# Four-layer vision network: Toeplitz gating, window attention, moving averages, depthwise convolution

A Trainium2 kernel in Tile, and a series of changes to it. Each change is traced through the code, then its result is given.

The kernel takes eight images of 192 channels by 56 x 56 pixels through four layers, each with its own SBUF and PSUM pools, and hands images between layers through DRAM tiles such as `x1`, `x2` and `xd`. In the attention layer `layer1_norm` normalizes the image in groups of windows, `layer1_scores` projects queries, keys and values, forms scores in the PSUM tile `S` and takes the softmax in `es`, and `layer1_mix` transposes the shares, multiplies them by the values, projects and adds the result into the image. The string `plan` lists the kinds of step to be interleaved for each group, under a manual schedule that names PE, Activation, DVE and Pool. Waits between engines and the reuse of slots follow from the recorded accesses to the tiles.

## The inputs

The reference program's inputs, by name, type and shape:

~~~text
x: float32 [8, 56, 56, 192]
L0_conv_p_w: float32 [576, 192]
L0_conv_p_b: float32 [576]
L0_conv_q_w: float32 [576, 192]
L0_conv_q_b: float32 [576]
L0_conv_v_w: float32 [576, 192]
L0_conv_v_b: float32 [576]
L0_conv_o_w: float32 [192, 576]
L0_conv_o_b: float32 [192]
L0_conv_slope: float32 [1, 576]
L0_conv_t1_w0: float32 [32, 1]
L0_conv_t1_b0: float32 [32]
L0_conv_t1_ws: float32 [3, 32, 32]
L0_conv_t1_bs: float32 [3, 32]
L0_conv_t1_wo: float32 [576, 32]
L0_conv_t1_bo: float32 [576]
L0_conv_t2_w0: float32 [32, 1]
L0_conv_t2_b0: float32 [32]
L0_conv_t2_ws: float32 [3, 32, 32]
L0_conv_t2_bs: float32 [3, 32]
L0_conv_t2_wo: float32 [576, 32]
L0_conv_t2_bo: float32 [576]
L1_conv_gamma: float32 [192]
L1_conv_beta: float32 [192]
L1_conv_w_qkv: float32 [192, 576]
L1_conv_b_qkv: float32 [576]
L1_conv_rel_table: float32 [169, 6]
L1_conv_w_proj: float32 [192, 192]
L1_conv_b_proj: float32 [192]
L1_conv_mask_matrix: float32 [64, 49, 49]
L2_conv_W_in: float32 [192, 384]
L2_conv_b_in: float32 [384]
L2_conv_conv_w: float32 [384, 1, 3, 3]
L2_conv_ln_g: float32 [384]
L2_conv_ln_b: float32 [384]
L2_conv_W_out: float32 [384, 192]
L2_conv_b_out: float32 [192]
L3_conv_dw_kernel: float32 [7, 7, 1, 192]
L3_conv_dw_bias: float32 [192]
L3_conv_ln_gamma: float32 [192]
L3_conv_ln_beta: float32 [192]
L3_conv_w0: float32 [192, 768]
L3_conv_b0: float32 [768]
L3_conv_w1: float32 [768, 192]
L3_conv_b1: float32 [192]
L3_conv_gamma: float32 [192]
~~~

## The kernel

This version passes the check below. Parts that the changes do not touch are left out, as marked.

~~~python
from contextlib import ExitStack
import numpy as np
import concourse.bass as bass
import concourse.tile as tile
from concourse import mybir
from concourse.masks import make_identity
from concourse._compat import with_exitstack
F32 = mybir.dt.float32
AF = mybir.ActivationFunctionType
ALU = mybir.AluOpType
AX = mybir.AxisListType
PSUM = bass.MemoryType.PSUM
DRAM = bass.MemoryType.DRAM
B, H, W, C = 8, 56, 56, 192
NT = H * W
TT = 392
NTT = NT // TT
D1 = 576
DCH = [(0, 128), (128, 128), (256, 128), (384, 128), (512, 64)]
NSUB = D1 // 64
PASSES = [((0, 1), (0, 1, 2, 3)), ((2, 3), (4, 5, 6, 7)), ((4,), (8,))]
DPERM = [128 * c + 32 * (s % 4) + i for cs, ss in PASSES[:2] for s in ss for c in cs for i in range(32)]
DPERM += range(512, D1)
HEADS, HD, WN = 6, 32, 49
MOVES = (((0, 96, 0, 0), (96, 128, 64, 1)), ((96, 128, 64, 1), (0, 96, 0, 0)), ((0, 64, 0, 1), (64, 128, 0, 1)))
PW, GW = 64 + WN, 4 * (64 + WN)
XR = 12 * GW + 64 - WN
CPERM = [6 * (q // 2) + 2 * j + q % 2 for j in range(3) for q in range(64)]
_CHANNELS = {
# ... lines 30 to 35 left out
IN_ORDER = {mybir.EngineType.PE, mybir.EngineType.Activation, mybir.EngineType.DVE}
C2 = 384
EXP = 768
NPAIR = H // 2
NB = NPAIR + 3
WS = 64
QR = 56 * 64
OP = 2 * WS
BAND = 4 * OP
BL = BAND + OP
CG = 16
# ... lines 47 to 50 left out
NH = NT // 2
NTH = NH // TT
PH = NPAIR // 2
QT = [(h0, k, min(4, (28 - h0) // 2)) for h0 in range(0, 28, 8) for k in range(min(4, (28 - h0) // 2))]
QROW = {28 * s + h0 + nk * r + k: 28 * s + h0 + 2 * k + r for s in range(2) for h0, k, nk in QT for r in range(2)}
_VECS = [
# ... lines 57 to 62 left out
VOFF = {}
NV = 0
# ... lines 65 to 67 left out
def _reversed(ap):
    dims = [list(d) for d in ap.ap]
    step, num = dims[-1]
    return bass.AP(ap.tensor, ap.offset + (num - 1) * step, dims[:-1] + [[-step, num]])
@with_exitstack
def kernel_body(ctx: ExitStack, tc: tile.TileContext, a: dict, out: bass.AP):
    nc = tc.nc
    nimg = a["x"].shape[0]
    const = ctx.enter_context(tc.tile_pool(name="const", bufs=1))
    dram = ctx.enter_context(tc.tile_pool(name="dram", bufs=1, space=DRAM))
    def load_halves(pool, src, name):
        t = pool.tile([128, 3, NH], F32, name=name)
        for s in range(2):
            nc.sync.dma_start(
                t[64 * s:64 * s + 64], src.rearrange("(j p) n -> p j n", p=64)[:, :, s * NH:(s + 1) * NH]
            )
        return t
    def resident(name, eng=nc.sync, pool=const):
        t = pool.tile(list(a[name].shape), F32, name=name + "_sb", bufs=1)
        eng.dma_start(t, a[name])
        return t
    vecs = resident("vecs")
    gmath = resident("gmath")
    def vec(name, i=0, rows=128):
        o = VOFF[name] + i
        return vecs[0:rows, o:o + 1]
    ident = const.tile([128, 128], F32, name="ident")
    make_identity(nc, ident)
    eps5 = const.tile([128, 1], F32, name="eps5")
    nc.gpsimd.memset(eps5, 1e-5)
    eps6 = const.tile([128, 1], F32, name="eps6")
    nc.gpsimd.memset(eps6, 1e-6)
    lsb = const.tile([128, 3], F32, name="lsb")
# ... lines 101 to 103 left out
    coef = [dram.tile([NSUB, 111, 64], F32, name=f"coef{i}") for i in range(2)]
    none = dram.tile([QR], F32, name="none")
    left, right = (dram.tile([(nimg * W + 64) * NSUB, QR], F32, name=n) for n in ("left", "right"))
    qv_row = lambda b, s: (b * NSUB + s) * W
    toep_row = lambda s: nimg * NSUB * W + 64 * s
    x1 = [dram.tile([C, NT], F32, name=f"x1_{b}") for b in range(nimg)]
    bmask = dram.tile([8, 128, 3 * 4 * 2 * WN], F32, name="bmask")
    wgd = dram.tile([128, 3, 3 * C], F32, name="wgd")
    zd = [dram.tile([OP, C, NB], F32, name=f"zd{b}") for b in range(nimg)]
    yd = [dram.tile([OP, C, NPAIR], F32, name=f"yd{b}") for b in range(nimg)]
    x2 = [dram.tile([C, NT], F32, name=f"x2_{b}") for b in range(nimg)]
    pd = [dram.tile([128, C2, P2], F32, name=f"pd{b}") for b in range(nimg)]
    md = [dram.tile([2 * W, C2, NPAIR], F32, name=f"md{b}") for b in range(nimg)]
    xd = [dram.tile([128, 3, NH], F32, name=f"xd{b}") for b in range(nimg)]
    def gn_piece(st, x, t):
        for j in range(3):
            nc.vector.bn_stats(st[:, j, t], x[:, j, bass.ts(t, TT)])
    def gn_aggregate(st, mv):
        nc.vector.bn_aggr(mv, st.rearrange("p j t s -> p (j t s)"))
    def gn_finish(mv, sc, sh, pool, psum, ptag):
        n = mv.shape[1]
        def over_groups(v, name):
            if ptag == "mm":
                ps = psum.tile([128, 512], F32, name=name, tag="mm", bufs=3)
            elif ptag == "y":
                ps = psum.tile([128, TT], F32, name=name, tag="y")
            elif ptag == "gn":
                ps = psum.tile([128, 3], F32, name=name, tag="gn", bufs=1)
            else:
                ps = psum.tile([128, 2, 512], F32, name=name, tag=ptag)[:, 0]
            nc.tensor.matmul(ps[:, 0:n], gmath, v, start=True, stop=True)
            return ps[:, 0:n]
        mean = pool.tile([128, n], F32, name="gh_mean")
        nc.vector.tensor_copy(mean, over_groups(mv[:, :, 0], "gh_m"))
        d = pool.tile([128, n], F32, name="gh_d")
# ... lines 139 to 145 left out
    def run(steps):
        for _ in steps:
            pass
    def ln_pieces(st, yl, ns):
        for n in ns:
            nc.vector.bn_stats(st[:, n], yl[:, :, n])
    def ln_var(st, nch, pool):
        P, _, n, _ = st.shape
        new = lambda name: pool.tile([P, 2, PH], F32, name=name)[:, :, 0:n]
# ... lines 155 to 162 left out
    def ln_rows(mean, var, eps, pool):
        P, _, n = var.shape
        new = lambda name: pool.tile([P, 2, PH], F32, name=name)[:, :, 0:n]
# ... lines 166 to 170 left out
    def in_halves(st):
        return st.rearrange("p (s n) k -> p s n k", s=2)
    def toeplitz_rows(psum, pool, rows):
        pos = pool.tile([32, 111], F32, name="pos", bufs=1)
        nc.scalar.dma_start(pos, a["pos"])
        wsT = pool.tile([32, 2, 3, 32], F32, name="wsT", bufs=1)
        nc.scalar.dma_start(wsT, a["wsT"])
        woT = pool.tile([32, 2, D1], F32, name="woT", bufs=1)
        nc.scalar.dma_start(woT, a["woT"])
        so = VOFF["slope"]
        pw = pool.tile([128, 5, 56], F32, name="pw", bufs=1)
# ... lines 182 to 193 left out
        dec = pool.tile([128, 5, 111], F32, name="dec", bufs=1)
# ... lines 195 to 197 left out
        for i in range(2):
            m = f"m{i + 1}_"
            h = pool.tile([32, 111], F32, name=f"h{i}")
# ... lines 201 to 203 left out
        for l in range(3):
            yield
            for i in range(2):
                ps = psum.tile([128, 2, 512], F32, name="hps", tag="qv")
                nc.tensor.matmul(ps[0:32, 0, 0:111], wsT[:, i, l, :], hs[i], start=True, stop=True)
                hs[i] = pool.tile([32, 111], F32, name=f"h{i}")
# ... lines 210 to 212 left out
        cts = [pool.tile([111, D1], F32, name=f"ct{i}", bufs=1) for i in range(2)]
        for c, (d0, M) in enumerate(DCH):
            yield
            cos = []
            for i in range(2):
                ps = psum.tile([128, 2, 512], F32, name="aps", tag="qv")
                nc.tensor.matmul(ps[0:M, 0, 0:111], woT[:, i, d0:d0 + M], hs[i], start=True, stop=True)
                co = pool.tile([128, 111], F32, name=f"co{i}")
# ... lines 221 to 225 left out
            for i in range(2):
                ps = psum.tile([128, 2, 512], F32, name="cps0", tag="qv")
# ... lines 228 to 231 left out
        zero = pool.tile([128, QR // 128], F32, name="zero", bufs=1)
        nc.gpsimd.memset(zero, 0.0)
        nc.scalar.dma_start(none.rearrange("(p n) -> p n", p=128), zero)
        parts = [z[toep_row(0):].rearrange("(s k) n -> k s n", k=64) for z in (left, right)]
        def row(i, w0):
            nc.sync.dma_start(
                parts[i][QROW[w0] if i else w0], coef[i][:, 55 - w0:111 - w0].rearrange("s l d -> s (l d)")
            )
        def zeros(i, k):
            nc.sync.dma_start(parts[i][k], none.partition_broadcast(NSUB))
        rows += [lambda i=i, k=k: zeros(i, k) for i in range(2) for k in range(W, 64)]
        rows += [lambda i=i, w0=w0: row(i, w0) for i in range(2) for w0 in range(W)]
    def build_bias_mask(psum, pool, masks):
        rev = pool.tile([WN, WN], F32, name="rev", bufs=1)
        nc.gpsimd.dma_start(rev, a["rev49"])
        raw = pool.tile([WN, HEADS, WN], F32, name="raw", bufs=1)
# ... lines 248 to 255 left out
        bt = pool.tile([128, HEADS, WN], F32, name="bt", bufs=1)
        nc.vector.memset(bt, 0.0)
        bp = psum.tile([128, 2, 512], F32, name="bp", tag="qv")[0:WN, 0, 0:HEADS * WN]
# ... lines 259 to 263 left out
        def load(g):
            mk = pool.tile([128, 4, WN], F32, name="mk")
            nc.gpsimd.memset(mk, 0.0)
            for r in range(2):
                nc.gpsimd.dma_start(mk[64 * r:64 * r + WN], mask[g, r])
            mks.append(mk)
        def add(g):
            bm = pool.tile([128, 3, 2, 2, 2, WN], F32, name="bmt", bufs=1)
            for h in range(HEADS):
                nc.vector.tensor_tensor(
                    bm[:, h % 3, h // 3], mks[g].rearrange("p (z y) m -> p y z m", z=2),
                    bt[:, h:h + 1].unsqueeze(1).to_broadcast([128, 2, 2, WN]), ALU.add,
                )
            nc.gpsimd.dma_start(bmask[g], bm.rearrange("p a b y z m -> p (a b y z m)"))
        load(0)
        masks += [lambda g=g: (load(g + 1) if g < 7 else None, add(g)) for g in range(8)]
    def layer0_load(b, pool):
        x = pool.tile([128, 3, NH], F32, name="x0")
        nc.gpsimd.dma_start(x, a["xq"][b])
        return x
    def layer0_in(b, x, pool, psum):
        sc, sh = scsh[:, 0, b:b + 1], scsh[:, 1, b:b + 1]
        st = pool.tile([128, 3, NTH, 6], F32, name="gh_st")
# ... lines 287 to 290 left out
        mv = pool.tile([128, 2], F32, name="gh_mv")
# ... lines 292 to 294 left out
        of = [psum.tile([128, 2, 512], F32, name=n, tag="qv")[:, 0, 0:1] for n in ("gh_m", )]
        nc.tensor.matmul(of[0], gmath, mv[:, 0:1], start=True, stop=True)
        mean, d = (pool.tile([128, 1], F32, name=n) for n in ("gh_mean", "gh_d"))
# ... lines 298 to 303 left out
        of.append(psum.tile([128, 2, 512], F32, name="gh_v", tag="qv")[:, 0, 0:1])
# ... lines 305 to 314 left out
    def layer0_qv(b, x, pool, psum, w_qv, b_qv, between):
# ... lines 316 to 336 left out
        for i, (h0, k, nk) in enumerate(QT):
            if k == 0:
                qv = pool.tile([2 * W, 2, NSUB, 4, 64], F32, name="qv", bufs=2)
            for at, (s0, s1) in enumerate(((0, 5), (5, NSUB))):
                n = 64 * (s1 - s0)
                ps = [psum.tile([2 * W, 2, 512], F32, name=f"qv{s}", tag="qv") for s in range(2)]
# ... lines 343 to 349 left out
                acts = [pool.tile([2 * W, 2, 320], F32, name="act", bufs=8) for _ in range(2)]
# ... lines 351 to 362 left out
    def layer0_block(b, s, raws):
        raw = [raws.tile([128, QR], F32, name=n) for n in ("lt", "rt")]
# ... lines 365 to 371 left out
    def layer0_operand(copy, raw, name, bufs, d0, nu, pool):
        c = pool.tile([128, 2, 8, W], F32, name=name, bufs=bufs)
        copy(c[:, 0:nu], raw.rearrange("p (w u d) -> p u d w", u=nu, d=64 // nu)[:, :, d0:d0 + 8])
        return c
    def layer0_products(op, nu, lc, rc):
        for i in range(8):
            for u in range(nu):
                nc.tensor.matmul(op[64 * u:64 * u + W, i, :], lc[:, u, i], rc[:, u, i], start=True, stop=True)
    def layer0_gate(g, o, x, xn, pool, psum, w_p, w_o, fresh):
        def project(t, u):
            c = 2 * g + u
            ps = psum.tile([128, 2, 512], F32, name="pj", bufs=1)
            for j in range(3):
                for s in range(2):
                    nc.tensor.matmul(
                        ps[:, s, 0:TT], w_p[64 * s:64 * s + 64, j, 128 * c:128 * c + 128],
                        xn[64 * s:64 * s + 64, j, bass.ts(t, TT)], start=(j == 0), stop=(j == 2),
                    )
            return ps
        def silu(u, ps, pp):
            nc.scalar.activation(pp[:, u], ps[:, :, 0:TT], AF.Silu, bias=vec("p_b", 2 * g + u))
        def turn(t, s, pp):
            ot = psum.tile([128, 8, 128], F32, name="ot", bufs=1)
            for i in range(7):
                nc.tensor.transpose(
                    ot[:, i, 0:64 + W], o[:, :, H // 2 * s + 7 * t + i], ident[0:64 + W, 0:64 + W]
                )
            xs = pp[:, :, s].rearrange("p u (i w) -> p u i w", i=7)
            ot = ot.rearrange("p i (u w) -> p u i w", u=2)[:, :, 0:7, 0:W]
            nc.vector.tensor_tensor(xs, xs, ot, ALU.mult)
        def out(t, j, pp):
            y = psum.tile([128, TT], F32, name="y")
# ... lines 404 to 414 left out
        new = lambda: pool.tile([128, 2, 2, TT], F32, name="pp", bufs=1)
# ... lines 416 to 436 left out
    def layer0_gate_last(o, x, xn, pool, psum, w_p, w_o):
        c = 4
        d0, M = DCH[c]
        for t in range(0, NTH, 2):
            ps = psum.tile([128, 2, 512], F32, name="pj", bufs=1)
# ... lines 442 to 448 left out
            pp = pool.tile([128, 2, 2, TT], F32, name="pp", bufs=1)[:, 0]
            nc.scalar.activation(pp, ps[:, :, 0:TT], AF.Silu, bias=vec("p_b", c))
            yield
            ot = psum.tile([128, 2, 512], F32, name="ot", bufs=1)
# ... lines 453 to 459 left out
            for j in range(3):
                if j == 0:
                    ys = [psum.tile([128, TT], F32, name="y") for _ in range(2)]
                else:
                    both = psum.tile([128, 2, 512], F32, name="yl", tag=("pj", "ot")[j - 1], bufs=1)
# ... lines 465 to 481 left out
    def layer0_mix(pool, raws, psum, ops, w_p, w_o, loaded):
        def load(b):
            x = pool.tile([128, 3, NH], F32, name="x0")
            nc.sync.dma_start(x, a["x"][b])
            return x
        def store(b, x):
            for s in range(2):
                nc.sync.dma_start(
                    x1[b].rearrange("(j p) n -> p j n", p=64)[:, :, s * NH:(s + 1) * NH], x[64 * s:64 * s + 64]
                )
# ... lines 492 to 499 left out
        def stats(b, x):
            st = pool.tile([128, 3, NTH, 6], F32, name="gh_st")
# ... lines 502 to 513 left out
        blocks, rcs, lcs = [], [], []
        copies = (nc.vector.tensor_copy, nc.scalar.copy)
        def block(k):
            if k < nimg * NSUB:
                blocks.append(layer0_block(*divmod(k, NSUB), raws))
        def right_operand():
            i = len(rcs)
            if i < len(todo):
                b, s, d0, nu = todo[i]
                rcs.append(layer0_operand(copies[i % 2], blocks[b * NSUB + s][1], "rc", 2, d0, nu, pool))
        def left_operand():
            i = len(lcs)
            if i < len(todo):
                b, s, d0, nu = todo[i]
                k = b * NSUB + s
                lcs.append(layer0_operand(nc.gpsimd.tensor_copy, blocks[k][0], "lc", 2, d0, nu, pool))
                if i + 1 < len(todo) and todo[i + 1][1] != s:
                    block(k + 2)
        block(0), block(1)
        x = [load(0)]
# ... lines 534 to 537 left out
        os = [pool.tile([64 + W, 128, H], F32, name=f"o{k}", bufs=1) for k in range(2)]
        last = os[0][0:W, 64:128].rearrange("p d h -> p (d h)").rearrange("p (c r) -> p c r", c=128)
        for b in range(nimg):
            for p, (chunks, subs) in enumerate(PASSES):
                nu = len(chunks)
                if p == 0 and b:
                    first = layer0_gate_last(last, x[b - 1], xn, pool, psum, w_p, w_o)
                elif p:
                    gate = layer0_gate(
                        p - 1, os[p - 1], x[b], xn, pool, psum, w_p, w_o, (0,) if p == 1 else (0, 2)
                    )
                    next(gate)
# ... lines 550 to 552 left out
                if p == 2 and b + 1 < nimg:
                    x.append(load(b + 1))
                for i, at in enumerate(range(0, 64 // nu * len(subs), 8)):
                    layer0_products(ops[n % 2], nu, lcs[n], rcs[n])
# ... lines 557 to 567 left out
                    if p == 0 and i == 11:
                        xn = pool.tile([128, 3, NH], F32, name="xn0", bufs=1)
# ... lines 570 to 583 left out
    def layer1_weights(pool, psum):
        w_qkv = resident("w_qkv", nc.gpsimd, pool)
        w_proj = resident("w_proj", nc.gpsimd, pool)
        ones2 = pool.tile([128, 128], F32, name="ones2", bufs=1)
        nc.gpsimd.memset(ones2, 0.0)
# ... lines 589 to 591 left out
        bv = pool.tile([128, 2], F32, name="bv", bufs=1)
        for name, t, parts in (("bq", bq, ((0, 128), (128, 128), (256, 128))), ("bv", bv, ((384, 128), (512, 64)))):
            ps = psum.tile([128, 2, 512], F32, name="bias", tag="qv")[:, 0]
            o = VOFF[name]
            for m, (c0, n) in enumerate(parts):
                for j in range(3):
                    nc.tensor.matmul(
                        ps[0:n, m:m + 1], w_qkv[0:64, j, c0:c0 + n], vec("be1", j, 64), start=(j == 0), stop=(j == 2)
                    )
                nc.vector.tensor_tensor(t[0:n, m:m + 1], ps[0:n, m:m + 1], vecs[0:n, o + m:o + m + 1], ALU.add)
        nc.vector.tensor_scalar(bq, bq, HD ** -0.5, None, ALU.mult)
        yield
        ps = psum.tile([128, 2, 512], F32, name="bias", tag="qv")[:, 0]
        for s in range(2):
            for j in range(3):
                for m, n in enumerate((128, 64)):
                    nc.tensor.matmul(
                        ps[64 * s:64 * s + 64, j:j + 1], w_proj[0:n, m, 64 * j:64 * j + 64], bv[0:n, m:m + 1],
                        start=(m == 0), stop=(m == 1),
                    )
        o = VOFF["bpr"]
        nc.vector.tensor_tensor(bpr, ps[:, 0:3], vecs[:, o:o + 3], ALU.add)
        for j in range(3):
            nc.vector.tensor_scalar(w_qkv[:, j], w_qkv[:, j], vec("g1", j), None, ALU.mult)
        for c0, n in ((0, 96), (224, 96)):
            cs = slice(c0, c0 + n)
            nc.vector.tensor_scalar(w_qkv[:, :, cs], w_qkv[:, :, cs], HD ** -0.5, None, ALU.mult)
        for which in range(3):
            yield
            cs = slice(which * C, (which + 1) * C)
            ps = psum.tile([128, 2, 512], F32, name="wmean", tag="qv")[:, 0, 0:C]
            for j in range(3):
# ... lines 624 to 637 left out
    def layer1_image(pool):
        return pool.tile([128, 3, H // 2, W], F32, name="x1")
    def in_slots(xr, at):
        v = xr[:, at:at + GW]
        dims = [list(d) for d in v.ap]
        return bass.AP(v.tensor, v.offset, [dims[0], [PW, 4], [64, 2], [1, WN]])
    def in_pairs(z):
        return z.rearrange("p (k z t) -> p k z t", z=2, t=WN)
    def layer1_norm(b, x, pool, psum, consts, first=False):
        ones32, sel = consts[4:]
        xr = pool.tile([128, XR], F32, name="xr")
# ... lines 649 to 652 left out
        rs = pool.tile([128, TT], F32, name="rs1", bufs=1)
        msq = pool.tile([128, TT], F32, name="msq", bufs=1)
        yield xr
        sc, sh = scsh1[:, 0, b:b + 1], scsh1[:, 1, b:b + 1]
        def windows(g):
# ... lines 658 to 665 left out
            copies += [(last[:, :, :, 0:4], xg[:, :, :, 52:56]), (last[:, :, :, 4:7], xg[:, :, :, 0:3])]
            for n, (dst, src) in enumerate(copies):
                if first and n % 3 == 1:
                    nc.scalar.activation(dst, src, AF.Identity, bias=sh, scale=sc)
                else:
                    eng = nc.vector if first and n % 3 == 2 else nc.gpsimd
                    eng.tensor_scalar(dst, src, sc, sh, ALU.mult, ALU.add)
                if n % 2:
                    yield
# ... lines 675 to 681 left out
        def finish(rows):
            nc.vector.tensor_scalar(rs[rows], rs[rows], 0.0, 1e-5, ALU.max, ALU.add)
            yield
            nc.scalar.activation(rs[rows], rs[rows], AF.Sqrt)
            yield
            nc.vector.reciprocal(rs[rows], rs[rows])
            yield
        def scaled(g):
            bp = psum.tile([128, 512], F32, name="rstd", tag="mm", bufs=3)[:, 0:TT]
            nc.tensor.matmul(bp, sel[32 * g:32 * g + 32], rs[32 * g:32 * g + 32], start=True, stop=True)
            for z in range(2):
                xs = blocks[:, g].rearrange("p c (k n) -> p c k n", n=PW)[:, :, :, 64 * z:64 * z + WN]
                by = bp[:, 4 * WN * z:4 * WN * (z + 1)].rearrange("p (k t) -> p k t", t=WN)
                by = by.unsqueeze(1).to_broadcast([128, 3, 4, WN])
                nc.vector.tensor_tensor(xs, xs, by, ALU.mult)
        for g0, n in ((0, 1), (1, 1), (2, 2)) if first else ((0, 2), (2, 2)):
            sqs = []
            for g in range(g0, g0 + n):
                yield from windows(g)
                sqs.append(pool.tile([128, 2, 3, 4 * WN], F32, name="sq", bufs=2))
                yield from squares(g, sqs[-1])
            ps = psum.tile([128, 512], F32, name="stat", tag="mm", bufs=3)
# ... lines 704 to 714 left out
            for z in range(2):
# ... lines 716 to 718 left out
                )
            to = slice(32 * g0, 32 * (g0 + n))
            nc.vector.tensor_tensor(rs[to], ps[rows, 0:TT], msq[rows], ALU.subtract)
            yield
            if first:
                yield from finish(to)
                for g in range(g0, g0 + n):
                    scaled(g)
                    yield
        if first:
            return
        yield from finish(slice(0, 128))
        for g in range(4):
            scaled(g)
            yield
    def layer1_scores(g, xr, pool, psum, S, es, consts):
        wg, bq = consts[0:2]
        qk = [pool.tile([96, 2, 2, TT], F32, name=f"qk{s}", bufs=1) for s in range(2)]
        v = [pool.tile([128, 4, C], F32, name=f"v{s}") for s in range(2)]
        def project(m):
            ps = [psum.tile([128, 512], F32, name="qk_ps", tag="mm", bufs=3)[:, 0:TT] for s in range(2)]
            for j in range(3):
                for s in range(2):
                    nc.tensor.matmul(
                        in_pairs(ps[s]), wg[64 * s:64 * s + 64, j, 128 * m:128 * m + 128],
                        in_slots(xr[64 * s:64 * s + 64], (3 * g + j) * GW), start=(j == 0), stop=(j == 2),
                    )
            for s in range(2):
                for i, (p0, p1, to, slot) in enumerate(MOVES[m]):
                    dst, src = qk[s][to:to + p1 - p0, i, slot], ps[s][p0:p1]
                    if i == 0:
                        nc.scalar.activation(dst, src, AF.Identity, bias=bq[p0:p1, m:m + 1])
                    else:
                        nc.vector.tensor_copy(dst, src)
        def values(k):
            ps = [psum.tile([128, 512], F32, name="v_ps", tag="mm", bufs=3)[:, 0:C] for s in range(2)]
            for j in range(3):
                for s in range(2):
                    t0 = (3 * g + j) * GW + PW * k
                    nc.tensor.matmul(
                        ps[s], xr[64 * s:64 * s + 64, t0:t0 + 128], wg[64 * s:64 * s + 64, j, 2 * C:3 * C],
                        start=(j == 0), stop=(j == 2),
                    )
            nc.scalar.copy(v[0][:, k], ps[0])
            nc.vector.tensor_copy(v[1][:, k], ps[1])
        def scores(s):
            bm = pool.tile([128, 24, WN], F32, name="bm")
            nc.sync.dma_start(bm.rearrange("p a b -> p (a b)"), bmask[4 * s + g])
            for y, hh, r, p, z in np.ndindex(2, 2, 3, 2, 2):
                at = WN * (2 * (2 * y + p) + z)
                nc.tensor.matmul(
                    S[64 * p:64 * p + WN, 8 * r + 4 * hh + 2 * y + z, 0:WN],
                    qk[s][32 * r:32 * r + 32, 0, hh, at:at + WN], qk[s][32 * r:32 * r + 32, 1, hh, at:at + WN],
                    start=True, stop=True,
                )
            ev = es[g % 2][s][:, :, 0:WN]
            nc.vector.tensor_tensor(ev, S[:, :, 0:WN], bm, ALU.add)
            mx = pool.tile([128, 24], F32, name="mx")
            nc.vector.tensor_reduce(mx, ev, AX.X, ALU.max)
            nc.gpsimd.tensor_tensor(ev, ev, mx.unsqueeze(2).to_broadcast([128, 24, WN]), ALU.subtract)
        def exponents(s):
            ev = es[g % 2][s][:, :, 0:WN]
            nc.scalar.activation(ev, ev, AF.Exp)
        def shares(s):
            ev = es[g % 2][s][:, :, 0:WN]
            sm = pool.tile([128, 24], F32, name="sm")
            nc.vector.tensor_reduce(sm, ev, AX.X, ALU.add)
            nc.vector.reciprocal(sm, sm)
            nc.gpsimd.tensor_tensor(ev, ev, sm.unsqueeze(2).to_broadcast([128, 24, WN]), ALU.mult)
        each = lambda f: [lambda s=s: f(s) for s in range(2)]
        return v, dict(
            Q=[lambda m=m: project(m) for m in range(3)], V=[lambda k=k: values(k) for k in range(4)], E=each(scores),
        ), dict(X=each(exponents), Y=each(shares))
    def layer1_mix(g, x, v, pool, psum, es, consts, st):
        w_proj, bpr = consts[2:4]
        ets = [pool.tile([128, 12, 128], F32, name="et") for _ in range(2)]
        oa = [pool.tile([128, 3, 4 * WN], F32, name=f"oa{s}", bufs=1) for s in range(2)]
        def turn(s, i):
            e, et = es[g % 2][s], ets[s]
            tp = psum.tile([128, 512], F32, name="et_ps", tag="et", bufs=2)
            for k in range(4):
                at = 8 * i + 2 * k
                nc.tensor.transpose(
                    tp[:, 128 * k:128 * k + 128], e[:, at:at + 2].rearrange("p a b -> p (a b)"), ident
                )
            dst = et[:, 4 * i:4 * i + 4].rearrange("p a b -> p (a b)")
            if i % 2 == 0:
                nc.scalar.copy(dst, tp)
            else:
                nc.vector.tensor_copy(dst, tp)
        def mix(s):
            et = ets[s]
            po = [psum.tile([128, 512], F32, name="po", tag="et", bufs=2) for _ in range(2)]
            for y, p, h, z in np.ndindex(2, 2, HEADS, 2):
                k = 2 * y + p
                row, col = (HD * h, 0) if h < 4 else (64 * z + HD * (h - 4), 4 * WN)
                nc.tensor.matmul(
                    po[z][row:row + HD, col + WN * k:col + WN * k + WN],
                    v[s][64 * z:64 * z + WN, k, HD * h:HD * h + HD],
                    et[64 * z:64 * z + WN, 4 * (h % 3) + 2 * (h // 3) + y, 64 * p:64 * p + WN],
                    start=True, stop=True,
                )
            for z in range(2):
                copy, rows = (nc.scalar.copy, nc.vector.tensor_copy)[z], slice(64 * z, 64 * z + 64)
                copy(oa[s][:, z], po[z][:, 0:4 * WN])
                copy(oa[s][rows, 2], po[z][rows, 4 * WN:8 * WN])
        by_row = lambda z: z.rearrange("p (w i j) -> p i w j", i=7, j=7)
        def project(j):
            out = []
            for z, (tag, bufs) in enumerate((("mm", 3), ("et", 2))):
                out.append(psum.tile([128, 512], F32, name=f"pr{z}", tag=tag, bufs=bufs)[:, 0:4 * WN])
                for s in range(2):
                    nc.tensor.matmul(
                        out[z][64 * s:64 * s + 64].rearrange("p (i w j) -> p i w j", i=7, j=7),
                        w_proj[:, 0, 64 * j:64 * j + 64], by_row(oa[s][:, z]), start=True, stop=False,
                    )
            for z in range(2):
                rows = slice(64 * z, 64 * z + 64)
                for s in range(2):
                    nc.tensor.matmul(
                        out[z][64 * s:64 * s + 64].rearrange("p (i w j) -> p i w j", i=7, j=7),
                        w_proj[rows, 1, 64 * j:64 * j + 64], by_row(oa[s][rows, 2]), start=False, stop=True,
                    )
            for z, w0, w1, c0 in ((0, 0, 28, 3), (1, 0, 25, 31), (1, 25, 28, 0)):
                xs = x[:, j, 7 * g:7 * g + 7, c0:c0 + w1 - w0]
                src = out[z].rearrange("p (i w) -> p i w", w=28)[:, :, w0:w1]
                nc.vector.scalar_tensor_tensor(xs, src, bpr[:, j:j + 1], xs, ALU.add, ALU.add)
        def statistics(j):
            nc.vector.bn_stats(st[:, j, g], x[:, j, 7 * g:7 * g + 7].rearrange("p h w -> p (h w)"))
        return dict(
            T=[lambda s=s, i=i: turn(s, i) for s in range(2) for i in range(3)],
            P=[lambda s=s: mix(s) for s in range(2)], R=[lambda j=j: project(j) for j in range(3)],
        ), [lambda j=j: statistics(j) for j in range(3)]
    def layer2_image(b, xpool, queue):
        x = xpool.tile([128, 3, R2, W], F32, name="x2")
        nc.gpsimd.memset(x[0:64, :, 0], 0.0)
        nc.gpsimd.memset(x[64:128, :, R2 - 3:R2], 0.0)
        src = x2[b].rearrange("(j p) (h w) -> p j h w", p=64, w=W)
        queue.dma_start(x[0:64, :, 1:R2], src[:, :, 0:R2 - 1])
        queue.dma_start(x[64:128, :, 0:R2 - 3], src[:, :, R2 - 1:H])
        return x
    def layer2_scale(b, x, pool):
        sc, sh = scsh2[:, 0, b:b + 1], scsh2[:, 1, b:b + 1]
        xn = pool.tile([128, 3, R2, 64], F32, name="xn2")
        nc.gpsimd.memset(xn[:, :, :, W:64], 0.0)
        tc.keep_in_program_order(nc.vector.tensor_scalar(xn[:, :, :, 0:W], x, sc, sh, ALU.mult, ALU.add))
        nc.gpsimd.memset(xn[0:64, :, 0, 0:W], 0.0)
        nc.gpsimd.memset(xn[64:128, :, R2 - 3:R2, 0:W], 0.0)
        return xn
    def layer2_in(b, xn, pool, psum, w_in, b_in, halfway):
        pt = pool.tile([128, C2, P2], F32, name="pt")
        nh = R2 // 2
        for i in range(nh):
            ns = 2 if i + nh < P2 else 1
            ps = psum.tile([128, 2, 512], F32, name="pin")
# ... lines 874 to 889 left out
    def layer2_mix(first):
        band = a["band2"]
        with ExitStack() as st:
            pool = st.enter_context(tc.tile_pool(reuse_waits="tile", name="mx", bufs=2))
            psum = st.enter_context(tc.tile_pool(reuse_waits="tile", name="mxp", bufs=2, space=PSUM))
            ema = resident("ema", nc.gpsimd, pool)
            NG = nimg * NPAIR
            dec = pool.tile([128, CG2 * nimg, NPAIR], F32, name="dec2", bufs=1)
# ... lines 898 to 900 left out
            def load(g):
                cs = slice(g * CG2, (g + 1) * CG2)
                wt = pool.tile([128, CG2, 256], F32, name="wt2")
                src = bass.AP(band.tensor, band.offset + g * CG2 * BL2, [[1, 128], [BL2, CG2], [1, 256]])
                n, queues = (CG2, (nc.sync,)) if g else (4, (nc.sync, nc.gpsimd, nc.scalar))
                nc.sync.dma_start(wt[:, 0:n], src[:, 0:n])
                zc = pool.tile([128, nimg, CG2, P2], F32, name="zc2")
                for b in range(nimg):
                    queues[b % len(queues)].dma_start(zc[:, b], pd[b][:, cs])
                if n < CG2:
                    nc.sync.dma_start(wt[:, n:CG2], src[:, n:CG2])
                return wt, zc
            def front(c4, wt, zc):
                ps = psum.tile([128, 2, 512], F32, name="cv2")
# ... lines 915 to 921 left out
                loc, rows, sums = (
                    pool.tile([128, 4 * NG], F32, name=z, bufs=n) for z, n in (("loc", 6), ("rows", 3), ("sums", 6))
# ... lines 924 to 938 left out
            def back(c4, yc, loc, sums):
                ps = psum.tile([2 * W, 2, 512], F32, name="mx2")
# ... lines 941 to 955 left out
            for g in range(n + 1):
                if g + 1 < n:
                    loaded.append(load(g + 1))
                yc = pool.tile([2 * W, nimg, CG2, NPAIR], F32, name="yc2") if g else None
# ... lines 960 to 970 left out
    def layer2_load(b, pool):
        ml = pool.tile([2 * W, C2, NPAIR], F32, name="ml", bufs=1)
        nc.sync.dma_start(ml, md[b])
        return ml
    def layer2_scaled(k, s, ml, rs, mr, n, pool):
        yt = pool.tile([2 * W, 4, C2], F32, name="yt2")
# ... lines 977 to 983 left out
    def layer2_turned(k, s, yt, y, psum):
        nn = min(4, PH - 4 * k)
        for m in range(3):
            tp = psum.tile([128, 4, 2 * W], F32, name="tp2")
# ... lines 988 to 993 left out
    def layer2_out(k, j, y, x, psum, w_out):
        n0 = 4 * k
        nt = 2 * W * min(4, PH - n0)
        ps = psum.tile([128, 512], F32, name="po2")
# ... lines 998 to 1005 left out
    def layer3_in(b, x, zp, pool, psum):
        sc = pool.tile([128, 1], F32, name="sc3")
        sh = pool.tile([128, 1], F32, name="sh3")
        st = pool.tile([128, 3, NTH, 6], F32, name="gh_st")
        mv = pool.tile([128, 1, 2], F32, name="gh_mv")
# ... lines 1011 to 1025 left out
        for j in range(3):
            zt = pool.tile([OP, 64, NB], F32, name="zt")
            nc.gpsimd.memset(zt[:, :, 0:1], 0.0)
            nc.gpsimd.memset(zt[:, :, NB - 1:NB], 0.0)
            for m0 in range(0, PH + 1, 4):
                yield
                tp = psum.tile([OP, 4, 2, 64], F32, name="zps")
# ... lines 1033 to 1046 left out
    def convolve(first, dwb):
        band = a["band"]
        with ExitStack() as st:
            pool = st.enter_context(tc.tile_pool(reuse_waits="tile", name="cv", bufs=2))
            psum = st.enter_context(tc.tile_pool(reuse_waits="tile", name="cvp", bufs=3, space=PSUM))
            for g in range(C // CG):
                cs = slice(g * CG, g * CG + CG)
                wt = pool.tile([OP, CG, BAND], F32, name="wt")
# ... lines 1055 to 1057 left out
                zc = pool.tile([OP, nimg, CG, NB], F32, name="zc")
# ... lines 1059 to 1062 left out
                yc = pool.tile([OP, nimg, CG, NPAIR], F32, name="yc")
                for c4 in range(0, CG, 4):
                    ps = psum.tile([OP, 2, 512], F32, name="cps")
# ... lines 1066 to 1085 left out
    def layer3_load(b, pool):
        yl = pool.tile([OP, C, NPAIR], F32, name="yl")
        nc.sync.dma_start(yl, yd[b])
        return yl
    def add_bias(y, dwb):
        nc.gpsimd.tensor_tensor(y, y, dwb.unsqueeze(2).to_broadcast(list(y.shape)), ALU.add)
    def layer3_image(b, pool):
        x = pool.tile([128, 3, NH], F32, name="x3")
        nc.sync.dma_start(x, xd[b])
        return x
    def layer3_norm(yl, pool, psum, dwb):
        y = pool.tile([128, 3, NH], F32, name="y3")
        yield y
        st = pool.tile([OP, NPAIR, 6], F32, name="ln_st")
# ... lines 1100 to 1109 left out
        def scaled(i0):
            yt = pool.tile([OP, 4, 3, 2, 64], F32, name="yt3")
            for i in range(min(4, PH - i0)):
                for s in range(2):
                    k = i if first else i0 + i
                    nc.vector.tensor_scalar(
                        yt[:, i, :, s], yl[:, :, PH * s + i0 + i].rearrange("p (j c) -> p j c", j=3),
                        rs[:, s, k:k + 1], mr[:, s, k:k + 1], ALU.mult, ALU.add,
                    )
            return yt
        ready = None
        for i0 in range(0, PH + 4, 4):
# ... lines 1122 to 1128 left out
            if ready is not None:
                i1 = i0 - 4
                ni = min(4, PH - i1)
                for j in range(3):
                    tp = psum.tile([128, 4, OP], F32, name="tp3")
# ... lines 1134 to 1146 left out
    def layer3_out(b, y, x, pool, psum, between):
        for t in range(NTH):
            ts = bass.ts(t, TT)
            hid = pool.tile([128, 6, 2, TT], F32, name="hid")
            for m in range(6):
                ps = psum.tile([128, 2, 512], F32, name="ph")
# ... lines 1153 to 1161 left out
            for j in range(3):
                ps = psum.tile([128, TT], F32, name="po3")
# ... lines 1164 to 1169 left out
                z = pool.tile([128, TT], F32, name="z3")
# ... lines 1171 to 1178 left out
    scsh, scsh1, scsh2 = (const.tile([128, 2, nimg], F32, name=n) for n in ("scsh", "scsh1", "scsh2"))
    mv1, mv2 = (const.tile([128, nimg, 2], F32, name=n) for n in ("mv1", "mv2"))
    bq, bpr = (const.tile([p, n], F32, name=z) for p, n, z in ((128, 3, "bq"), (128, 3, "bpr")))
    raws = ExitStack()
    blocks = raws.enter_context(tc.tile_pool(reuse_waits="tile", name="raws", bufs=2, side="right"))
    with ExitStack() as st:
        pool = st.enter_context(tc.tile_pool(reuse_waits="tile", name="qv", bufs=2))
        psum = st.enter_context(tc.tile_pool(reuse_waits="tile", name="qvp", bufs=4, space=PSUM))
        w_qv = resident("w_qv", nc.scalar, pool)
        b_qv = pool.tile([2 * W, 2, D1], F32, name="b_qv", bufs=1)
        nc.scalar.dma_start(b_qv.rearrange("p a d -> p (a d)"), a["b_qv"].partition_broadcast(2 * W))
        tz = st.enter_context(tc.tile_pool(reuse_waits="tile", name="tz", bufs=2))
# ... lines 1191 to 1200 left out
        def pop(todo, n=1):
            for _ in range(min(n, len(todo))):
                todo.pop(0)()
# ... lines 1204 to 1227 left out
    with ExitStack() as st:
        pool = st.enter_context(tc.tile_pool(reuse_waits="tile", name="mix", bufs=2))
        psum = st.enter_context(tc.tile_pool(reuse_waits="tile", name="mixp", bufs=2, space=PSUM))
        w_p = resident("w_p", nc.gpsimd, pool)
        w_o = resident("w_o", nc.gpsimd, pool)
        ops = [psum.tile([128, 8, H], F32, name=f"op{k}", bufs=1) for k in range(2)]
# ... lines 1234 to 1236 left out
        def loaded():
            raws.close()
            xpool = images.enter_context(tc.tile_pool(reuse_waits="tile", name="l1x", bufs=3, side="right"))
            x.append(xpool)
            for _ in range(-nimg % 3):
                xpool.tile([128, 3, H // 2, W], F32, name="x1")
# ... lines 1243 to 1249 left out
    with ExitStack() as st:
        pool = st.enter_context(tc.tile_pool(reuse_waits="tile", name="l1", bufs=2))
        psum = st.enter_context(tc.tile_pool(reuse_waits="tile", name="l1p", bufs=1, space=PSUM))
        wg = pool.tile([128, 3, 3 * C], F32, name="wg", bufs=1)
        nc.scalar.dma_start(wg, wgd)
        w_proj = resident("w_proj", nc.scalar, pool)
        ones32 = pool.tile([128, 32], F32, name="ones32", bufs=1)
        sel = pool.tile([128, 128], F32, name="sel", bufs=1)
# ... lines 1258 to 1265 left out
        S = psum.tile([128, 24, 64], F32, name="S")
        es = [[pool.tile([128, 24, 64], F32, name=f"e{k}{s}", bufs=1) for s in range(2)] for k in range(2)]
# ... lines 1268 to 1272 left out
        if nimg > 1:
            x.append(layer1_image(xpool))
            for g in range(4):
                rolled(x1[1], x[1], g, False)
        values, ahead, softmax = layer1_scores(0, xr[0], pool, psum, S, es, consts)
        for kind in "QVVQVVQEE":
# ... lines 1279 to 1282 left out
        plan = "X Q Y V X G V Q Y N T T T N V N P N G N N T T T N Q N P N G V N E N R N R G E N R".split()
        st.enter_context(tc.manual_schedule(
            engines={mybir.EngineType.PE, mybir.EngineType.Activation, mybir.EngineType.DVE, mybir.EngineType.Pool}
        ))
        last = slice(nimg - 1, nimg)
        gn, stats = [], []
        for b in range(nimg):
            gn.append(pool.tile([128, 3, NTH, 6], F32, name="gh_st"))
# ... lines 1291 to 1294 left out
            for g in range(4):
                if g == 1 and b + 2 < nimg:
                    x.append(layer1_image(xpool))
                if g and b + 2 < nimg:
                    for piece in ((), (0,), (1, 2), (3,))[g]:
                        rolled(x1[b + 2], x[b + 2], piece, False)
                if g == 1 and b == 0:
                    run(gn_finish(mv1[:, last], scsh1[:, 0, last], scsh1[:, 1, last], pool, psum, "mm"))
# ... lines 1303 to 1324 left out
    with ExitStack() as st:
        xpool = st.enter_context(tc.tile_pool(reuse_waits="tile", name="l2x", bufs=2, side="right"))
        pool = st.enter_context(tc.tile_pool(reuse_waits="tile", name="l2i", bufs=2))
        psum = st.enter_context(tc.tile_pool(reuse_waits="tile", name="l2ip", bufs=4, space=PSUM))
# ... lines 1329 to 1335 left out
            def halfway():
                if b + 1 < nimg:
                    xn.append(layer2_scale(b + 1, x[b + 1], pool))
# ... lines 1339 to 1341 left out
    with ExitStack() as st:
        mpool = st.enter_context(tc.tile_pool(reuse_waits="tile", name="l2m", bufs=1, side="right"))
        ml = [mpool.tile([2 * W, C2, NPAIR], F32, name="ml")]
        layer2_mix(ml[0])
        pool = st.enter_context(tc.tile_pool(reuse_waits="tile", name="l2o", bufs=2))
        psum = st.enter_context(tc.tile_pool(reuse_waits="tile", name="l2op", bufs=2, space=PSUM))
        w_out = resident("w_out", nc.gpsimd, pool)
        zp = pool.tile([128, 3, H // 2 + 2, WS], F32, name="zp", bufs=1)
# ... lines 1350 to 1354 left out
        stat = lambda: pool.tile([2 * W, NPAIR, 6], F32, name="ln_st")
        rows, own, steps, ready, y = [None], stat(), iter(()), None, None
        def scaled(b, k, s):
            if b:
                return layer2_scaled(k, s, ml[b], *rows[0], 4 * k, pool)
            if s == 0:
                ns = slice(4 * k, min(4 * k + 4, PH))
                ln_pieces(own, ml[0], [PH * r + n for r in range(2) for n in range(ns.start, ns.stop)])
                rows[0] = ln_rows(*ln_var(in_halves(own)[:, :, ns], C2, pool), eps5, pool)
            return layer2_scaled(k, s, ml[0], *rows[0], 0, pool)
        groups = [(b, k) for b in range(nimg) for k in range(4)]
        for n in range(-1, len(groups)):
# ... lines 1367 to 1374 left out
            y_next = pool.tile([128, 3, 2, 8 * W], F32, name="y2") if after else None
# ... lines 1376 to 1397 left out
    with ExitStack() as st:
        lpool = st.enter_context(tc.tile_pool(reuse_waits="tile", name="l3y", bufs=2, side="right"))
        dwb = lpool.tile([OP, C], F32, name="dwb", bufs=1)
        nc.gpsimd.dma_start(dwb, a["dw_b"].partition_broadcast(OP))
        yl = [lpool.tile([OP, C, NPAIR], F32, name="yl")]
        convolve(yl[0], dwb)
        pool = st.enter_context(tc.tile_pool(reuse_waits="tile", name="l3o", bufs=2))
        psum = st.enter_context(tc.tile_pool(reuse_waits="tile", name="l3op", bufs=2, space=PSUM))
# ... lines 1406 to 1414 left out
        def between():
            next(own, None)
            next(steps, None)
# ... lines 1418 to 1426 left out
def _lay_out(inp):
# ... lines 1428 to 1430 left out
    def cols(v, p, n):
        o = np.zeros((128, n), np.float32)
        v = np.concatenate([v, np.zeros(p * n - v.size, np.float32)])
        o[:p] = v.reshape(n, p).T
        return o
    def both(v):
        return np.tile(v.reshape(3, 64).T, (2, 1))
# ... lines 1438 to 1474 left out
    w_proj = np.stack([w_proj[0:128], np.tile(w_proj[128:C], (2, 1))], axis=1)
# ... lines 1476 to 1480 left out
    twice = lambda w: np.tile(w.reshape((3, 64) + w.shape[1:]).swapaxes(0, 1), (2,) + (1,) * w.ndim)
# ... lines 1482 to 1503 left out
def kernel(**inputs):
# ... lines 1505 to 1509 left out
    for name, v in laid.items():
        arrays[f"in_{name}_dram"] = v
        args[name] = nc.dram_tensor(f"in_{name}_dram", v.shape, F32, kind="ExternalInput").ap()
    out = nc.dram_tensor("out_0_dram", (B, C, NT), F32, kind="ExternalOutput").ap()
# ... lines 1514 to 1519 left out
~~~

## The check

Each version is built for the chip and then run in the instruction-level simulator with its race detector on. The run must end, and the outputs must be finite and agree with the reference within bounds. A version can fail by a data race (a PSUM bank conflict among them), a semaphore race, a deadlock, NaN or inf, wrong values, a read of memory that it has not written, or a refusal by the build. The simulator fills memory that was never written with NaN and refuses most reads of bytes that still belong to an earlier tile. Tile gives a tile its slot at its first write; tiles of one tag take their slots in the order in which the code first writes them, while other ready work may be reordered; a deadlock over slots is found when the kernel is built.

## Change 1, to the kernel above

~~~diff
--- before.py
+++ after.py
@@ -530,12 +530,13 @@
                 if i + 1 < len(todo) and todo[i + 1][1] != s:
                     block(k + 2)
         block(0), block(1)
-        x = [load(0)]
         for _ in range(2):
             right_operand()
             left_operand()
         n, gate, first, side, xn = 0, iter(()), iter(()), iter(()), None
+        w_p, w_o = (resident(n, nc.gpsimd, pool) for n in ("w_p", "w_o"))
         os = [pool.tile([64 + W, 128, H], F32, name=f"o{k}", bufs=1) for k in range(2)]
+        x = [load(0)]
         last = os[0][0:W, 64:128].rearrange("p d h -> p (d h)").rearrange("p (c r) -> p c r", c=128)
         for b in range(nimg):
             for p, (chunks, subs) in enumerate(PASSES):
@@ -599,7 +600,8 @@
                         ps[0:n, m:m + 1], w_qkv[0:64, j, c0:c0 + n], vec("be1", j, 64), start=(j == 0), stop=(j == 2)
                     )
                 nc.vector.tensor_tensor(t[0:n, m:m + 1], ps[0:n, m:m + 1], vecs[0:n, o + m:o + m + 1], ALU.add)
-        nc.vector.tensor_scalar(bq, bq, HD ** -0.5, None, ALU.mult)
+        for m, r in enumerate((slice(0, 96), slice(96, 128), slice(0, 64))):
+            nc.vector.tensor_scalar(bq[r, m:m + 1], bq[r, m:m + 1], HD ** -0.5, None, ALU.mult)
         yield
         ps = psum.tile([128, 2, 512], F32, name="bias", tag="qv")[:, 0]
         for s in range(2):
@@ -682,9 +684,9 @@
         def finish(rows):
             nc.vector.tensor_scalar(rs[rows], rs[rows], 0.0, 1e-5, ALU.max, ALU.add)
             yield
-            nc.scalar.activation(rs[rows], rs[rows], AF.Sqrt)
-            yield
-            nc.vector.reciprocal(rs[rows], rs[rows])
+            nc.scalar.activation(rs[rows], rs[rows], AF.Ln)
+            yield
+            nc.scalar.activation(rs[rows], rs[rows], AF.Exp, scale=-0.5)
             yield
         def scaled(g):
             bp = psum.tile([128, 512], F32, name="rstd", tag="mm", bufs=3)[:, 0:TT]
~~~

The change loads `w_p` and `w_o` again inside `layer0_mix`, issues `load(0)` later, scales `bq` by row ranges and computes `rs` with `Ln` and `Exp`. Two things are to be checked: whether the second `w_p` and `w_o` tiles can take the single slots of those the caller already requested, and whether the scaled `bq` rows are exactly those that `project` adds to queries.

`resident` requests each tile with `name=name + "_sb", bufs=1` from the pool it is given. Both requests for `w_p` go to the `mix` pool and so meet in one slot, and `w_o` does the same. The caller's tiles are filled by loads on `nc.gpsimd` ahead of `layer0_mix`. Inside it the assignment rebinds both names, and the calls of `layer0_gate` and `layer0_gate_last` stand below it, so they read the new tiles. The new load waits for the old slot's release, which rests on an earlier load, and no circle arises. `load(0)` still precedes the loop over `b`.

`project` adds `bq[p0:p1, m:m + 1]` only for `i == 0`. The first entries of `MOVES` give rows 0 to 96 of column 0, 96 to 128 of column 1 and 0 to 64 of column 2. These are the three scaled ranges, 192 rows together.

In `finish` the argument of `Ln` is at least 1e-5, exp(-0.5 ln v) equals v to the power -1/2, and the three `yield` lines remain.

Verdict: it passes the check.

Result: the version passed the check.

## Change 2, to the kernel above

~~~diff
--- before.py
+++ after.py
@@ -733,7 +733,7 @@
             yield
     def layer1_scores(g, xr, pool, psum, S, es, consts):
         wg, bq = consts[0:2]
-        qk = [pool.tile([96, 2, 2, TT], F32, name=f"qk{s}", bufs=1) for s in range(2)]
+        qk = [pool.tile([128, 2, 2, TT], F32, name=f"qk{s}", bufs=1) for s in range(2)]
         v = [pool.tile([128, 4, C], F32, name=f"v{s}") for s in range(2)]
         def project(m):
             ps = [psum.tile([128, 512], F32, name="qk_ps", tag="mm", bufs=3)[:, 0:TT] for s in range(2)]
@@ -744,12 +744,16 @@
                         in_slots(xr[64 * s:64 * s + 64], (3 * g + j) * GW), start=(j == 0), stop=(j == 2),
                     )
             for s in range(2):
-                for i, (p0, p1, to, slot) in enumerate(MOVES[m]):
-                    dst, src = qk[s][to:to + p1 - p0, i, slot], ps[s][p0:p1]
-                    if i == 0:
-                        nc.scalar.activation(dst, src, AF.Identity, bias=bq[p0:p1, m:m + 1])
-                    else:
-                        nc.vector.tensor_copy(dst, src)
+                if m == 0:
+                    nc.scalar.activation(qk[s][:, 0, 0], ps[s], AF.Identity, bias=bq[:, 0:1])
+                    continue
+                if m == 2:
+                    nc.scalar.activation(qk[s][0:64, 0, 1], ps[s][0:64], AF.Identity, bias=bq[0:64, 1:2])
+                dst, src = (qk[s][:, 1, 0], ps[s]) if m == 1 else (qk[s][0:64, 1, 1], ps[s][64:128])
+                if s == 0:
+                    nc.scalar.copy(dst, src)
+                else:
+                    nc.vector.tensor_copy(dst, src)
         def values(k):
             ps = [psum.tile([128, 512], F32, name="v_ps", tag="mm", bufs=3)[:, 0:C] for s in range(2)]
             for j in range(3):
~~~

The change gives `qk` 128 rows and replaces the `MOVES` copies in `project` with copies chosen by `m` and `s`. Two things are to be checked: whether the `bq` column added for `m == 2` holds the bias of those query rows, and whether every row of both slots of `qk` that `scores` reads has been written with its own head.

`layer1_weights` fills column `m` of `bq` from the 128 columns of `w_qkv` that begin at 128·m. Its scaling loop `((0, 96), (224, 96))` marks the query columns, so rows 0 to 64 for `m == 2` are columns 256 to 320, with their bias in column 2. The new line takes `bq[0:64, 1:2]`, the bias of columns 128 to 192, which are keys. That is a wrong value, visible only when outputs are compared.

`scores` still reads rows `32 * r:32 * r + 32` for `r` up to 2, of both slots `hh`. The new `project` fills slot 0 in full, for queries at `m == 0` and keys at `m == 1`. In slot 1 it writes only `qk[s][0:64, 0, 1]` and `qk[s][0:64, 1, 1]`. The two 32-row entries of `MOVES` that went to row 64 of slot 1 are gone.

The first call of `scores` has `s` 0. At `y` 0, `hh` 1, `r` 2 its matmul takes rows 64 to 96 of slot 1 of `qk0` for both operands. Neither has a writer, so the read is refused before the wrong bias can show.

Verdict: it reads memory that it has not written, or goes out of bounds.

Result: the version read memory that it had not written, or went out of bounds.

~~~text
RuntimeError: Attempt to read data for sbuf tensor qk0_17225 (id: 1498) accessed memory that's potentially conflicting with
  - o0_6253 (line 538, id: 601)
  - o1_6254 (line 538, id: 602)
~~~

## Change 3, to the kernel above

~~~diff
--- before.py
+++ after.py
@@ -822,32 +822,57 @@
                 copy, rows = (nc.scalar.copy, nc.vector.tensor_copy)[z], slice(64 * z, 64 * z + 64)
                 copy(oa[s][:, z], po[z][:, 0:4 * WN])
                 copy(oa[s][rows, 2], po[z][rows, 4 * WN:8 * WN])
-        by_row = lambda z: z.rearrange("p (w i j) -> p i w j", i=7, j=7)
-        def project(j):
-            out = []
-            for z, (tag, bufs) in enumerate((("mm", 3), ("et", 2))):
-                out.append(psum.tile([128, 512], F32, name=f"pr{z}", tag=tag, bufs=bufs)[:, 0:4 * WN])
+        def update(j, rows, w, c):
+            xs = x[:, j, 7 * g:7 * g + 7, c:c + w]
+            nc.vector.scalar_tensor_tensor(xs, rows, bpr[:, j:j + 1], xs, ALU.add, ALU.add)
+        by_row = lambda v: v.rearrange("p (w i j) -> p i w j", i=7, j=7)
+        wide = lambda ps: ps[:, 0:TT].rearrange("p (i w j) -> p i w j", i=7, j=7)
+        half = lambda ps: ps[:, 0:4 * WN].rearrange("p (i w j) -> p i w j", i=7, j=7)
+        new = lambda: psum.tile([128, 512], F32, name="pr", tag="mm", bufs=3)
+        pr = []
+        def rest(j, z, out):
+            for s in range(2):
+                rows = slice(64 * z, 64 * z + 64)
+                nc.tensor.matmul(
+                    out[64 * s:64 * s + 64], w_proj[rows, 1, 64 * j:64 * j + 64], by_row(oa[s][rows, 2]),
+                    start=False, stop=True,
+                )
+        def add(j):
+            rows = pr[j][:, 0:TT].rearrange("p (i w) -> p i w", w=W)
+            update(j, rows[:, :, 0:53], 53, 3)
+            update(j, rows[:, :, 53:56], 3, 0)
+        def project_two():
+            for j in range(2):
+                pr.append(new())
                 for s in range(2):
                     nc.tensor.matmul(
-                        out[z][64 * s:64 * s + 64].rearrange("p (i w j) -> p i w j", i=7, j=7),
-                        w_proj[:, 0, 64 * j:64 * j + 64], by_row(oa[s][:, z]), start=True, stop=False,
-                    )
+                        wide(pr[j])[64 * s:64 * s + 64], w_proj[:, 0, 64 * j:64 * j + 64],
+                        by_row(oa[s][:, 0:2].rearrange("p z n -> p (z n)")), start=True, stop=False,
+                    )
+            for zs in ((0, 1), (1, 0)):
+                for j, z in enumerate(zs):
+                    rest(j, z, wide(pr[j])[:, :, 4 * z:4 * z + 4])
+            add(0)
+        def project_one():
+            add(1)
+            ps = [new() for _ in range(2)]
             for z in range(2):
-                rows = slice(64 * z, 64 * z + 64)
                 for s in range(2):
                     nc.tensor.matmul(
-                        out[z][64 * s:64 * s + 64].rearrange("p (i w j) -> p i w j", i=7, j=7),
-                        w_proj[rows, 1, 64 * j:64 * j + 64], by_row(oa[s][rows, 2]), start=False, stop=True,
-                    )
-            for z, w0, w1, c0 in ((0, 0, 28, 3), (1, 0, 25, 31), (1, 25, 28, 0)):
-                xs = x[:, j, 7 * g:7 * g + 7, c0:c0 + w1 - w0]
-                src = out[z].rearrange("p (i w) -> p i w", w=28)[:, :, w0:w1]
-                nc.vector.scalar_tensor_tensor(xs, src, bpr[:, j:j + 1], xs, ALU.add, ALU.add)
+                        half(ps[z])[64 * s:64 * s + 64], w_proj[:, 0, 128:192], by_row(oa[s][:, z]),
+                        start=True, stop=False,
+                    )
+            for z in range(2):
+                rest(2, z, half(ps[z]))
+            rows = [p[:, 0:4 * WN].rearrange("p (i w) -> p i w", w=28) for p in ps]
+            update(2, rows[0], 28, 3)
+            update(2, rows[1][:, :, 0:25], 25, 31)
+            update(2, rows[1][:, :, 25:28], 3, 0)
         def statistics(j):
             nc.vector.bn_stats(st[:, j, g], x[:, j, 7 * g:7 * g + 7].rearrange("p h w -> p (h w)"))
         return dict(
             T=[lambda s=s, i=i: turn(s, i) for s in range(2) for i in range(3)],
-            P=[lambda s=s: mix(s) for s in range(2)], R=[lambda j=j: project(j) for j in range(3)],
+            P=[lambda s=s: mix(s) for s in range(2)], R=[project_two, project_one],
         ), [lambda j=j: statistics(j) for j in range(3)]
     def layer2_image(b, xpool, queue):
         x = xpool.tile([128, 3, R2, W], F32, name="x2")
@@ -1280,7 +1305,7 @@
             for _ in range(4):
                 next(own, None)
         run(own)
-        plan = "X Q Y V X G V Q Y N T T T N V N P N G N N T T T N Q N P N G V N E N R N R G E N R".split()
+        plan = "X Q Y V X G V Q Y N T T T N V N P N G N N T T T N Q N P N G V N E N R N G E N R N".split()
         st.enter_context(tc.manual_schedule(
             engines={mybir.EngineType.PE, mybir.EngineType.Activation, mybir.EngineType.DVE, mybir.EngineType.Pool}
         ))
~~~

The change replaces three `project(j)` calls with `project_two` and `project_one`, keeps their outputs in `mm` PSUM tiles, and reorders `plan`. Two things are to be checked: whether the three `mm` slots suffice while `pr` stays live between the two R steps, and whether `rest` adds the remaining heads exactly once to every column that the `start=True` matmuls opened.

`project_two` takes two `mm` tiles for `pr`, and `add(0)` reads the first out before the closure ends, so one stays live. `project_one` begins with `add(1)`, which reads that one out, and then requests two. In the order in which the code issues them, the two closures need at most two of the three slots at once.

The `start=True` matmuls open 392 columns of each `pr[j]`. The loop over `zs` issues `rest(0, 0)`, `rest(1, 1)`, `rest(0, 1)`, `rest(1, 0)`, and each adds 196 columns, so every column gets its remaining heads once.

What breaks is the bank. `pr[0]` is `[128, 512]` in F32, exactly one 2 KiB bank. `rest(0, 0)` has its stationary rows at partition 0, `rest(0, 1)` at partition 64, and for `s` 0 both write partitions 0 to 63. The Trainium skill, in its page on PSUM, leaves it to software to keep different row tiles off one bank, and its TensorE page lets such matmuls overlap although they issue in order. Between the two stand three matmuls. `rest(1, 1)` has already needed the same `oa` rows, and what it may wait for is their copy, not `rest(0, 0)`, so no wait orders the two. The two PE writes race.

Verdict: it fails with a data race.

Result: the version failed with a data race.

~~~text
PsumBankConflict: PSUM bank conflict (core 0): PE WRITE(pr_17811) and the earlier PE WRITE(pr_17811) both use PSUM bank 4, partitions 0-31, and nothing orders them: the earlier instruction is PE instruction #10798 and engine PE is only synchronized with PE instructions through #10744. PSUM collision: two Tensor Engine matmuls from different row tiles (stationary operands at SBUF partitions 0 and 64, tiling mode 64x64) write the same PSUM bank quadrant (partitions 0-63 and 0-63) without ordering. The PE array runs different row tiles of one tiling mode concurrently; on trn2 this is NRT error 1004 (PSUM_COLLISION) at 4 or more fp32 columns per matmul and silently wrong sums at 1-2 columns. Order the two with a semaphore wait, or put them on different banks. (neuron-cc's scheduler fences such pairs, in a pass concourse does not run; Tile serializes the accesses to each PSUM bank.)
[cut]
~~~
